# Gated cross-attention with MLP, then a top-2 mixture-of-experts layer

A Trainium2 kernel in Tile, and a series of changes to it. Each change is traced through the code, then its result is given.

Per batch the kernel normalises x, computes cross-attention of four head groups against the context, passes the result through an MLP and adds it to x with a gate. This part runs in `step(s)`, which interleaves maxima, scores, exponents and value sums with side work from `late`, with PE, Activation, DVE and SP in code order. Routing then picks two experts per token, and `run_tiles` works through tiles of 128 rows of one expert each: an indirect DMA gathers the rows, PE applies the expert's weights held in `w_all`, and a second indirect DMA scatters the results. The pieces of the shared expert fill gaps on PE, and tiles from index `SURE` on run inside `tc.If`. Waits between engines are generated from the access history of each tile, and rotating tiles get a slot at their first write.

## The inputs

The reference program's inputs, by name, type and shape:

~~~text
x: float32 [4, 512, 256]
ctx_768: float32 [4, 1601, 192]
g_xattn: float32 [1]
g_ffn: float32 [1]
L0_xattn_Wq: float32 [256, 256]
L0_xattn_bq: float32 [256]
L0_xattn_Wk: float32 [192, 256]
L0_xattn_bk: float32 [256]
L0_xattn_Wv: float32 [192, 256]
L0_xattn_bv: float32 [256]
L0_xattn_W1: float32 [256, 512]
L0_xattn_b1: float32 [512]
L0_xattn_W2: float32 [512, 256]
L0_xattn_b2: float32 [256]
L0_ffn_Wg_s: float32 [512, 256]
L0_ffn_Wu_s: float32 [512, 256]
L0_ffn_Wd_s: float32 [256, 512]
L0_ffn_Wg: float32 [8, 512, 256]
L0_ffn_Wu: float32 [8, 512, 256]
L0_ffn_Wd: float32 [8, 256, 512]
L0_ffn_Wr: float32 [8, 256]
L0_ffn_rb: float32 [8]
~~~

## The kernel

This version passes the check below. Parts that the changes do not touch are left out, as marked.

~~~python
import itertools
from contextlib import ExitStack
import concourse.bass as bass
import concourse.tile as tile
from concourse import mybir
from concourse.masks import make_identity, make_upper_triangular
from concourse._compat import with_exitstack
FP = mybir.dt.float32
AF = mybir.ActivationFunctionType
ALU = mybir.AluOpType
AX = mybir.AxisListType
PSUM = bass.MemoryType.PSUM
P = 128
EPS = 1e-5
HD = 16
HS = 32
HPG = P // HS
TOP = 2
I32 = mybir.dt.int32
U32 = mybir.dt.uint32
BF = mybir.dt.bfloat16
@with_exitstack
# ... lines 23 to 46 left out
):
    nc = tc.nc
    B, D, M = ctxT.shape
    NT, H = x.shape
    S = NT // B
    NTB = S // P
    G = wq.shape[1] // P
    NG = B * G
    NH = G * HPG
    KC = D // 2
    NKT = -(-M // P)
    NCH = 4
    CH = -(-M // NCH)
    chunks = [(c * CH, min(CH, M - c * CH)) for c in range(NCH)]
    NW = M // S
    assert S == NTB * P and NW * S < M and M - NW * S <= P and NTB * NW + 1 == NKT
    ktiles = [(t * P, min(P, M - t * P)) for t in range(NKT)]
    NE = wgT.shape[0]
    NR = NE - 1
    I = wgT.shape[2]
    NI = I // P
    NF = w1.shape[1] // P
    SCALE = 1.0 / HD**0.5
    const = ctx.enter_context(tc.tile_pool(name="const", bufs=1))
    resid = ctx.enter_context(tc.tile_pool(name="resid", bufs=1))
    ident = const.tile([P, P], FP, name="ident")
    make_identity(nc, ident)
    xs = []
    for b in range(B):
        xb = resid.tile([P, NTB, H], FP, name=f"xb{b}")
        xs.append(xb)
    def load_x(b):
        nc.sync.dma_start(
            out=xs[b], in_=x[b * S : (b + 1) * S, :].rearrange("(t p) h -> p t h", p=P)
        )
    x2T = resid.tile([P, 2, NT], FP, name="x2T")
    TILES = (TOP * NT + NR * (P - 1)) // P
    rows_x = tc.dram_tile([NT, H], FP, name="rows_x")
    rows_y = tc.dram_tile([TOP * NT, H], FP, name="rows_y")
    lgt = resid.tile([P, NT // P, NR], FP, name="lgt")
    def load_expert(e, w):
        nc.sync.dma_start(
            out=w[:, 0:2, :], in_=wgT[e].rearrange("(c p) i -> p c i", p=P)
        )
        nc.sync.dma_start(
            out=w[:, 2:4, :], in_=wuT[e].rearrange("(c p) i -> p c i", p=P)
        )
        nc.sync.dma_start(
            out=w[:, 4:6, :].rearrange("p c (k h) -> p (c k) h", h=H),
            in_=wdT[e].rearrange("(c p) h -> p c h", p=P),
        )
    gt = const.tile([P, 2], FP, name="gt")
    bq_t = const.tile([P, G], FP, name="bq_t")
    b1_t = const.tile([P, NF], FP, name="b1_t")
    rb_t = const.tile([P, NR], FP, name="rb_t")
    ord_t = const.tile([P, NR], FP, name="ord_t")
    wr_t = const.tile([P, 2, NR], FP, name="wr_t")
    w_sh = resid.tile([P, 6, I], FP, name="w_sh")
    last = ExitStack()
    p2 = last.enter_context(tc.tile_pool(name="p2", bufs=2))
    p1 = last.enter_context(tc.tile_pool(name="p1", bufs=1))
    w1_t = p1.tile([P, 2, NF * P], FP, name="w1_t")
    w2_t = p1.tile([P, NF, H], FP, name="w2_t")
    b2_t = p1.tile([P, H], FP, name="b2_t")
    xattn = ExitStack()
    sp2 = xattn.enter_context(tc.tile_pool(name="sp2", bufs=2, side="right"))
    sp1 = xattn.enter_context(tc.tile_pool(name="sp1", bufs=1, side="right"))
    esp = xattn.enter_context(tc.tile_pool(name="esp", bufs=10, side="right"))
    wq_t = sp1.tile([P, 2, G * P], FP, name="wq_t")
    wq_d = sp1.tile([P, 2, NH * HD], FP, name="wq_d")
    bq_d = sp1.tile([P, 2], FP, name="bq_d")
    wk_t = sp1.tile([KC + 1, 2, NH * HD], FP, name="wk_t")
    wv_t = sp1.tile([KC + 1, 2, G * P], FP, name="wv_t")
    ps_ms = ctx.enter_context(tc.tile_pool(name="ps_ms", bufs=1, space=PSUM))
    ps_av = ctx.enter_context(tc.tile_pool(name="ps_av", bufs=1, space=PSUM))
    ps_sc = xattn.enter_context(tc.tile_pool(name="ps_sc", bufs=3, space=PSUM))
    ps_mx = xattn.enter_context(tc.tile_pool(name="ps_mx", bufs=3, space=PSUM))
    ctx_t = sp1.tile([KC + 1, 2, M], FP, name="ctx_t")
    nc.vector.memset(ctx_t[KC : KC + 1, 1, :], 1.0)
    ks = [sp1.tile([P, M], FP, name=f"ks_{n}") for n in range(3)]
    qs = [sp1.tile([P, S], FP, name=f"qs_{n}") for n in range(2)]
    vs = [sp1.tile([P, NH, HS], FP, name=f"vs_{n}") for n in range(NKT + 2)]
    neg = sp1.tile([P, NTB, HPG, HS], FP, name="neg")
    for t in ks:
        nc.gpsimd.memset(t, 1.0)
    nc.gpsimd.memset(neg, 0.0)
    for n, t in enumerate(vs):
        engine = nc.gpsimd if n % 2 else nc.vector
        engine.memset(t[:, :, HD:], 1.0)
    def load_ctx(b, parts=((0, M),)):
        for o, n in parts:
            nc.sync.dma_start(
                out=ctx_t[:KC, :, o : o + n],
                in_=ctxT[b].rearrange("(c p) m -> p c m", p=KC)[:, :, o : o + n],
            )
    wk_slots = p1.tile([P, NF, S], FP, tag="hid", name="wk_slots")[: KC + 1, :2, :]
    def first_loads():
        nc.scalar.dma_start(out=wk_slots[:KC], in_=wk.rearrange("(c p) n -> p c n", p=KC))
        nc.sync.dma_start(
            out=wk_slots[KC : KC + 1, 1, :].rearrange("o (g p) -> o g p", p=P),
            in_=bk.rearrange("(o p) g -> o g p", o=1),
        )
        load_ctx(0, chunks[:2])
        load_x(0)
        load_ctx(0, chunks[2:])
        nc.sync.dma_start(out=wq_t, in_=wq.rearrange("(c p) n -> p c n", p=P))
        nc.scalar.dma_start(out=bq_t, in_=bq)
        nc.scalar.dma_start(out=gt, in_=gates.partition_broadcast(P))
        nc.scalar.dma_start(
            out=wv_t[KC : KC + 1, 1, :], in_=bv.rearrange("(o n) -> o n", o=1)
        )
        nc.sync.dma_start(out=wv_t[:KC], in_=wv.rearrange("(c p) n -> p c n", p=KC))
    def other_loads():
        for n in range(2):
            nc.sync.dma_start(
                out=bq_d[n * HPG * HD : (n + 1) * HPG * HD, :],
                in_=bq.rearrange("(j r) (h g) -> g j r h", r=HS, g=2)[n, :, :HD, :],
            )
        for b in range(1, B):
            load_x(b)
        for h in range(NH):
            nc.sync.dma_start(
                out=w1_t[h * HD % P : h * HD % P + HD, h * HD // P, :],
                in_=w1[h * HS : h * HS + HD, :],
            )
        nc.sync.dma_start(out=b1_t, in_=b1)
        nc.sync.dma_start(out=w2_t, in_=w2.rearrange("(c p) n -> p c n", p=P))
        nc.sync.dma_start(out=b2_t, in_=b2.partition_broadcast(P))
        nc.sync.dma_start(out=rb_t, in_=rb.partition_broadcast(P))
        nc.sync.dma_start(out=ord_t, in_=order.partition_broadcast(P))
        nc.sync.dma_start(out=wr_t, in_=wrT.rearrange("(c p) e -> p c e", p=P))
    tg = const.tile([P, 2], FP, name="tg")
    def ln_stats(mv, t, src):
        st = p2.tile([P, 6], FP, tag="bnst")
        nc.vector.bn_stats(st, src)
        nc.vector.bn_aggr(mv[:, t, :], st)
    mv1 = const.tile([P, NT // P, 2], FP, name="mv1")
    rstd1 = const.tile([P, NT // P], FP, name="rstd1")
    mv2 = const.tile([P, NT // P, 2], FP, name="mv2")
    rstd2 = const.tile([P, NT // P], FP, name="rstd2")
    xnT, qT, qA, mxs = {}, {}, {}, {}
    qd, kd, hid, oR, oS, oT, toks, ys = {}, {}, {}, {}, {}, {}, {}, {}
    def side():
        return ps_ms.tile([P, S], FP, tag="ms", name="ms")
    def rows(b):
        return slice(b * NTB, (b + 1) * NTB)
    def stats1(b, t):
        ln_stats(mv1, b * NTB + t, xs[b][:, t, :])
    def rstd_of(b, mv, rstd, engine):
        var = p2.tile([P, NTB], FP, tag="var")
        nc.vector.tensor_scalar(var, mv[:, rows(b), 1], EPS, None, ALU.add)
        first = p2.tile([P, NTB], I32, tag="first")
# ... lines 199 to 202 left out
        for n in range(3):
            sq = p2.tile([P, NTB], FP, tag="sq")
# ... lines 205 to 214 left out
    def apply(b, mv, rstd, engine):
        xn[b] = p2.tile([P, NTB, H], FP, tag="xn", name=f"xn_{b}")
        for t in range(NTB):
            tt = b * NTB + t
            engine.tensor_scalar(
                xn[b][:, t, :],
                xs[b][:, t, :],
                mv[:, tt, 0:1],
                rstd[:, tt : tt + 1],
                ALU.subtract,
                ALU.mult,
            )
    def turned(b, c, dst, ps):
        ps = side() if ps is None else ps
        for t in range(NTB):
            nc.tensor.transpose(
                ps[:, t * P : (t + 1) * P], xn[b][:, t, c * P : (c + 1) * P], ident
            )
        nc.scalar.copy(dst, ps)
    def make_xnT(b, c, ps=None):
        if c == 0:
            xnT[b] = sp1.tile([P, 2, S], FP, tag="xnT", name=f"xnT_{b}")
        turned(b, c, xnT[b][:, c, :], ps)
    def half_of(h):
        return slice(0, S) if h is None else slice(h * S // 2, (h + 1) * S // 2)
    def home_of(i):
        qT[i] = qs[i % 2]
        mxs[i] = sp2.tile([P, NTB, HPG, NCH], FP, tag="mxs", name=f"mxs_{i}")
    def first_q(i, ps=None):
        home_of(i)
        ps = side() if ps is None else ps
        for c in range(2):
            nc.tensor.matmul(
                ps,
                lhsT=wq_t[:, c, i * P : (i + 1) * P],
                rhs=xnT[0][:, c, :],
                start=(c == 0),
                stop=(c == 1),
            )
        nc.scalar.activation(qT[i], ps, AF.Identity, bias=bq_t[:, i : i + 1])
    def make_q(b, h2, h):
# ... lines 256 to 265 left out
        if not h:
            qd[b, h2] = sp1.tile([P, S], FP, tag="qd", name=f"qd_{b}_{h2}")
        nc.scalar.activation(
            qd[b, h2][:, n], ps[:, n], AF.Identity, bias=bq_d[:, h2 : h2 + 1]
        )
    def spread_q(i):
        b, g = divmod(i, G)
        home_of(i)
        for j in range(HPG):
            r = (g % 2 * HPG + j) * HD
            nc.sync.dma_start(
                out=qT[i][j * HS : j * HS + HD, :], in_=qd[b, g // 2][r : r + HD, :]
            )
    def make_k(b, h2, part, ps=None):
        if part == 0:
            kd[b, h2] = sp1.tile([P, M], FP, tag="kd", bufs=2, name=f"kd_{b}_{h2}")
        o, n = chunks[part]
        ps = side() if ps is None else ps
        for c in range(2):
            r = slice(0, KC + c)
            nc.tensor.matmul(
                ps[:, :n],
                lhsT=wk_t[r, c, h2 * P : (h2 + 1) * P],
                rhs=ctx_t[r, c, o : o + n],
                start=(c == 0),
                stop=(c == 1),
            )
        nc.scalar.copy(kd[b, h2][:, o : o + n], ps[:, :n])
    def spread(i, queues=(nc.sync,)):
        b, g = divmod(i, G)
        for j in range(HPG):
            r = (g % 2 * HPG + j) * HD
            queues[j % len(queues)].dma_start(
                out=ks[i % 3][j * HS : j * HS + HD, :], in_=kd[b, g // 2][r : r + HD, :]
            )
    def v_of(b, kt):
        return vs[(b * NKT + kt) % (NKT + 2)]
    def make_v(b, kt):
        o, n = ktiles[kt]
        ps = side()
        heads = wv_t.rearrange("p c (h d) -> p c h d", d=HS)
        for c in range(2):
            r = slice(0, KC + c)
            nc.tensor.matmul(
                ps[:n, : NH * HD],
                lhsT=ctx_t[r, c, o : o + n],
                rhs=heads[r, c, :, :HD],
                start=(c == 0),
                stop=(c == 1),
            )
        nc.scalar.copy(
            v_of(b, kt)[:n, :, :HD],
            ps[:n, : NH * HD].rearrange("p (h d) -> p h d", d=HD),
        )
    def slot_of(j):
        return slice(j * HS, (j + 1) * HS)
    REST = M - NW * S
    def maximum(i, u, j, ps, n=0):
        last = u == NTB * NW
        qb, c = (n, NW) if last else divmod(u, NW)
        nc.tensor.matmul(
            ps[:, n * REST : (n + 1) * REST] if last else ps,
            lhsT=qT[i][slot_of(j), qb * P : (qb + 1) * P],
            rhs=ks[i % 3][slot_of(j), c * S : min(c * S + S, M)],
            start=True,
            stop=True,
        )
    def reduce_max(i, u, j, ps):
        if u < NTB * NW:
            qb, c = divmod(u, NW)
            nc.vector.tensor_reduce(mxs[i][:, qb, j, c : c + 1], ps, AX.X, ALU.max)
        else:
            nc.vector.tensor_reduce(
                mxs[i][:, :, j, NW : NW + 1].rearrange("p t o -> p (t o)"),
                ps[:, : NTB * REST].rearrange("p (t k) -> p t k", k=REST),
                AX.X,
                ALU.max,
            )
    def run(burst):
        made = []
        for first, then, at, j, pool, tag in burst:
            made.append(pool.tile([P, S], FP, tag=tag, name=tag))
            first(*at, j, made[-1])
        for n in range(1, NTB):
            for (first, then, at, j, pool, tag), ps in zip(burst, made):
                if first is maximum and at[1] == NTB * NW:
                    first(*at, j, ps, n)
        return [lambda b=b, ps=ps: b[1](*b[2], b[3], ps) for b, ps in zip(burst, made)]
    def negate(i):
        nc.vector.tensor_reduce(
            neg[:, :, :, HD : HD + 1].rearrange("p t j o -> p (t j o)"),
            mxs[i].rearrange("p t j c -> p (t j) c"),
            AX.X,
            ALU.max,
            negate=True,
        )
    negT = {}
    def turn_neg(i):
        negT[i] = side()
        for t in range(NTB):
            nc.tensor.transpose(
                negT[i][:, t * P : (t + 1) * P],
                neg[:, t].rearrange("p j d -> p (j d)"),
                ident,
            )
    def qA_add(i):
        qA[i] = sp2.tile([P, S], FP, tag="qA", name=f"qA_{i}")
        nc.vector.tensor_tensor(qA[i], qT[i], negT[i], ALU.add)
    def score(i, kt, j, ps):
        o, n = ktiles[kt]
        r = slot_of(j)
        nc.tensor.matmul(
            ps[:n, :], lhsT=ks[i % 3][r, o : o + n], rhs=qA[i][r, :], start=True, stop=True
        )
    es, avs = {}, {}
    def exponent(i, kt, j, ps):
        n = ktiles[kt][1]
        es[(i * NKT + kt) % 2, j] = esp.tile([P, S], FP, tag="es", name="es")
        nc.scalar.activation(es[(i * NKT + kt) % 2, j][:n], ps[:n], AF.Exp, scale=SCALE)
    av = {}
    def add_values(i, kt, h=None):
        b, g = divmod(i, G)
        if kt == 0:
            av[i] = ps_av.tile([P, S], FP, tag="av", name=f"av_{i}")
# ... lines 390 to 399 left out
        if kt == NKT - 1 and h != 0:
            avs[i] = p2.tile([P, S], FP, tag="avs", name=f"avs_{i}")
            nc.vector.tensor_copy(avs[i], av[i])
    def collect(i):
        b, g = divmod(i, G)
        if g % 2 == 0:
            oR[b] = p1.tile([P, S], FP, tag="oR", name=f"oR_{i}")
            oS[b] = p1.tile([P, S], FP, tag="oS", name=f"oS_{i}")
        for j in range(HPG):
            r = (g % 2 * HPG + j) * HD
            for n, to in enumerate((oR[b], oS[b])):
                o = j * HS + n * HD
                nc.sync.dma_start(out=to[r : r + HD, :], in_=avs[i][o : o + HD, :])
    LOTS = 8
    def divide(b, h2, t):
        if h2 == t == 0:
            oT[b] = p1.tile([P, 2, S], FP, tag="oT", name=f"oT_{b}")
        n = slice(t * S // LOTS, (t + 1) * S // LOTS)
        nc.vector.reciprocal(oS[b][:, n], oS[b][:, n])
        nc.vector.tensor_tensor(oT[b][:, h2, n], oR[b][:, n], oS[b][:, n], ALU.mult)
    def normalize(i):
        b, g = divmod(i, G)
        if g == 2:
            toks[b] = p1.tile([P, NTB, P], FP, tag="oS", name=f"toks_{b}")
# ... lines 424 to 429 left out
        rec = p2.tile([P, NTB, HPG, 1], FP, tag="rec")
# ... lines 431 to 442 left out
    def make_oT(b):
        ps = side()
        for t in range(NTB):
            nc.tensor.transpose(ps[:, t * P : (t + 1) * P], toks[b][:, t, :], ident)
        nc.scalar.copy(oT[b][:, 1, :], ps)
    def mlp_in(b, f, h=None):
        if f == 0 and not h:
            hid[b] = p1.tile([P, NF, S], FP, tag="hid", name=f"hid_{b}")
# ... lines 451 to 461 left out
    def mlp_out(b, t, h=None):
# ... lines 463 to 472 left out
        if not h:
            ys[b, t] = p2.tile([P, H], FP, tag="y", name=f"y_{b}_{t}")
        nc.vector.tensor_tensor(ys[b, t][:, n], ps[:, n], b2_t[:, n], ALU.add)
    def residual(b, t):
        xt = xs[b][:, t, :]
        nc.vector.scalar_tensor_tensor(xt, ys[b, t], tg[:, 0:1], xt, ALU.mult, ALU.add)
        ln_stats(mv2, b * NTB + t, xt)
    def route(b, part):
        if part == 0:
            nc.sync.dma_start(
# ... lines 483 to 506 left out
    LAST = NG * NKT - 1
    late = {s: [] for s in range(-2, LAST + 1)}
    large = set()
    def put(where, i, kt, work, *args):
        if where is late and work not in (spread, spread_q, collect, divide, load_ctx, load_expert, stats1, rstd_of, apply, residual):
            large.add(i * NKT + kt)
        where[i * NKT + kt].append(lambda: work(*args))
    def put_all(i, kts, pieces):
        for kt, piece in zip(kts, pieces, strict=True):
            put(late, i, kt, *piece)
    for b in range(B):
# ... lines 518 to 530 left out
        if b:
# ... lines 532 to 538 left out
            put(late, i + 1, 11, rstd_of, b - 1, mv2, rstd2, nc.gpsimd)
            put(late, i + 1, 11, apply, b - 1, mv2, rstd2, nc.gpsimd)
            put_all(i + 2, (8, 9, 10, 12), [(route, b - 1, n) for n in range(4)])
        put_all(i + 2, range(2, 2 + LOTS), [(divide, b, 0, t) for t in range(LOTS)])
        if nb:
            put(late, i, 4, load_ctx, nb)
            for t in range(NTB):
                put(late, i, 6 + t, stats1, nb, t)
            put(late, i + 1, 3, rstd_of, nb, mv1, rstd1, nc.gpsimd)
            put(late, i + 1, 3, apply, nb, mv1, rstd1, nc.gpsimd)
            if not b:
                put(late, i + 1, 8, load_expert, 0, w_sh)
            put_all(i + 2, range(NCH), [(make_k, nb, 0, part) for part in range(NCH)])
            put(late, i + 2, NCH - 1, spread, i + 4)
            put_all(i + 2, (4, 5), [(make_xnT, nb, c) for c in range(2)])
            put_all(i + 2, (6, 7), [(make_q, nb, 0, h) for h in range(2)])
            put(late, i + 2, 7, spread_q, i + 4)
            put(late, i + 3, 0, spread, i + 5)
            put(late, i + 3, 2, spread_q, i + 5)
            vals = [(make_v, nb, kt) for kt in range(NKT)]
            put_all(i + 1, (12,), vals[:1])
            put_all(i + 3, [kt for kt in range(NKT) if kt != NKT - 2], vals[1:])
    for kt in range(NKT - NCH, NKT):
        put(late, 0, kt - (NKT - NCH) - 2, make_v, 0, kt)
    def step(s):
        scores = divmod(s + 1, NKT) if 0 <= s + 1 <= LAST else None
        mi, u = divmod(s + 2, NKT)
        maxima = (mi + 1, u) if mi + 1 < NG else None
        turning = u == 0 and mi < NG
        halves = maxima and s > 0 and s % NKT and s not in large
        if turning:
            negate(mi)
        for half in range(2):
            burst = []
            for n in range(2):
                if scores and not maxima and not half:
                    burst.append((score, exponent, scores, 2 * n, ps_sc, "sc"))
                    burst.append((score, exponent, scores, 2 * n + 1, ps_mx, "mx"))
                if scores and maxima:
                    burst.append((score, exponent, scores, 2 * half + n, ps_sc, "sc"))
                if maxima:
                    burst.append((maximum, reduce_max, maxima, 2 - 2 * half + n, ps_mx, "mx"))
            empty = run(burst)
            if half and turning:
                qA_add(mi)
            for bank in empty:
                bank()
            if not half:
                if s >= 0:
                    add_values(*divmod(s, NKT), 0 if halves else None)
                if turning:
                    turn_neg(mi)
        if halves:
            add_values(*divmod(s, NKT), 1)
        for work in late[s]:
            work()
    with tc.manual_schedule(
        engines={
            mybir.EngineType.PE,
            mybir.EngineType.Activation,
            mybir.EngineType.DVE,
            mybir.EngineType.SP,
        }
    ):
        first_loads()
        for c in range(2):
            r = slice(0, KC + c)
            nc.scalar.copy(
                wk_t[r, c, :].rearrange("p (h d) -> p h d", d=HD),
                wk_slots[r, c, :].rearrange("p (h d) -> p h d", d=HS)[:, :, :HD],
            )
        for t in range(NTB):
            stats1(0, t)
        rstd_of(0, mv1, rstd1, nc.vector)
        apply(0, mv1, rstd1, nc.vector)
        for part in range(NCH):
            pool, tag = (ps_mx, "mx") if part == NCH - 1 else (ps_sc, "sc")
            make_k(0, 0, part, ps=pool.tile([P, S], FP, tag=tag, name="k0"))
        spread(0, (nc.sync, nc.scalar, nc.sync, nc.sync))
        make_k(0, 1, 0)
        for c in range(2):
            make_xnT(0, c, ps_mx.tile([P, S], FP, tag="mx", name="xnT0"))
        first_q(0, ps_sc.tile([P, S], FP, tag="sc", name="q0"))
        spread(1)
        for u in range(NKT):
            banks = [(ps_mx, "mx") if j % 2 else (ps_sc, "sc") for j in range(HPG)]
            for bank in run([(maximum, reduce_max, (0, u), j, *banks[j]) for j in range(HPG)]):
                bank()
            if u == 0:
                first_q(1)
            elif u < NCH:
                make_k(0, 1, u)
            else:
# ... lines 632 to 644 left out
    w_pool = ctx.enter_context(tc.tile_pool(name="w_pool", bufs=1, side="right"))
    up_pool = ctx.enter_context(tc.tile_pool(name="up_pool", bufs=2, side="right"))
    ps_g = ctx.enter_context(tc.tile_pool(name="ps_g", bufs=2, space=PSUM))
    ps_u = ctx.enter_context(tc.tile_pool(name="ps_u", bufs=2, space=PSUM))
    ps_o = ctx.enter_context(tc.tile_pool(name="ps_o", bufs=2, space=PSUM))
    w_all = w_pool.tile([P, NR, 6, I], FP, name="w_all")
# ... lines 651 to 653 left out
    def shared_pieces(b):
        hT, gp = {}, {}
        def half(f, ps, off):
            for c in range(2):
                nc.tensor.matmul(
                    ps,
                    lhsT=w_sh[:, off + c, f * P : (f + 1) * P],
                    rhs=x2T[:, c, b * S : (b + 1) * S],
                    start=(c == 0),
                    stop=(c == 1),
                )
        def gate(f):
            gp[f] = ps_g.tile([P, S], FP, tag="g", name="gp")
            half(f, gp[f], 0)
        def up(f):
            ps = ps_u.tile([P, S], FP, tag="u", name="up")
            half(f, ps, 2)
            sg = up_pool.tile([P, S], FP, tag="sg")
            nc.scalar.activation(sg, gp[f], AF.Silu)
            hT[f] = up_pool.tile([P, S], FP, tag="hT", name=f"hT_{b}_{f}", bufs=6)
            nc.vector.tensor_tensor(hT[f], sg, ps, ALU.mult)
        def down(t):
            op = ps_o.tile([P, H], FP, tag="o", name="op")
            for f in range(NI):
                nc.tensor.matmul(
                    op,
                    lhsT=hT[f][:, t * P : (t + 1) * P],
                    rhs=wd_sh[:, f, :],
                    start=(f == 0),
                    stop=(f == NI - 1),
                )
            xt = xs[b][:, t, :]
            nc.vector.scalar_tensor_tensor(xt, op, tg[:, 1:2], xt, ALU.mult, ALU.add)
        for f in range(NI):
            yield lambda: gate(f)
            yield lambda: up(f)
        for t in range(NTB):
            yield lambda: down(t)
    shared = (piece for b in range(B) for piece in shared_pieces(b))
    def fill(n):
        for _ in range(n):
            next(shared)()
    with tc.manual_schedule(engines={mybir.EngineType.PE}):
# ... lines 697 to 710 left out
        for part in range(4):
            if part < 3:
                fill(1)
            route(B - 1, part)
    last.close()
    moe = ctx.enter_context(tc.tile_pool(name="moe", bufs=1, reuse_waits="tile"))
    work = ctx.enter_context(tc.tile_pool(name="work", bufs=2, reuse_waits="tile"))
    NTT = NT // P
    NJ = TOP * NTT
    shp = [P, NTT, NR]
    triu = moe.tile([P, P], FP, name="triu")
    make_upper_triangular(nc, triu, 1.0, diag=False)
    ones = moe.tile([P, P], FP, name="ones")
    nc.gpsimd.memset(ones, 1.0)
    steps_i = moe.tile([P, P], I32, name="steps_i")
    nc.gpsimd.iota(steps_i, pattern=[[1, P]], base=0, channel_multiplier=0)
    steps = moe.tile([P, P], FP, name="steps")
    nc.vector.tensor_copy(steps, steps_i)
    pair_i = moe.tile([P, NJ, 2], I32, name="pair_i")
    nc.gpsimd.iota(pair_i[:, :, 0], pattern=[[1, NJ]], base=-NJ, channel_multiplier=0)
    nc.gpsimd.iota(pair_i[:, :, 1], pattern=[[0, NJ]], base=0, channel_multiplier=1)
    pair = moe.tile([P, NJ, 2], BF, name="pair")
    nc.vector.tensor_copy(pair, pair_i)
    xg = [moe.tile([P, H], FP, name=f"xg_{n}") for n in range(4)]
    for t in xg:
        nc.gpsimd.memset(t, 0.0)
    prob = moe.tile(shp, FP, name="prob")
    picks = [moe.tile(shp, FP, name=f"pick{k}") for k in range(TOP)]
    cws = [moe.tile([P, NTT], FP, name=f"cw{k}") for k in range(TOP)]
    tile_e = moe.tile([1, TILES], I32, name="tile_e")
    tiles_used = moe.tile([1, 1], I32, name="tiles_used")
    place = moe.tile([P, NJ], FP, name="place")
    at_tile = moe.tile([P, NJ], FP, name="at_tile")
    at_row = moe.tile([P, NJ], FP, name="at_row")
    dest = moe.tile([P, TILES], U32, name="dest")
    token = moe.tile([P, TILES], U32, name="token")
    hits = moe.tile(shp, FP, name="hits")
    both = moe.tile(shp, FP, name="both")
    def choose():
        ordb = ord_t.unsqueeze(1).to_broadcast(shp)
        nc.scalar.activation(prob, lgt, AF.Sigmoid)
        left = moe.tile(shp, FP, name="left")
        top = moe.tile([P, NTT, 1], FP, name="top")
        top2 = top.rearrange("p t o -> p (t o)")
        def first_best(dst, src):
            nc.vector.tensor_reduce(top2, src, AX.X, ALU.max)
            nc.vector.tensor_tensor(hits, src, top.to_broadcast(shp), ALU.is_equal)
            nc.vector.tensor_tensor(hits, hits, ordb, ALU.mult)
            nc.vector.tensor_reduce(top2, hits, AX.X, ALU.max)
            nc.vector.tensor_tensor(dst, ordb, top.to_broadcast(shp), ALU.is_equal)
# ... lines 761 to 764 left out
    def find_places():
        flat = both.rearrange("p t e -> p (t e)")
        before = ps_ms.tile([P, S], FP, tag="ms", name="before")[:, : NTT * NR]
        nc.tensor.matmul(before, lhsT=triu, rhs=flat, start=True, stop=True)
        total = ps_av.tile([P, S], FP, tag="av", name="total")[:, : NTT * NR]
        nc.tensor.matmul(total, lhsT=ones, rhs=flat, start=True, stop=True)
        tot = moe.tile(shp, FP, name="tot")
        nc.vector.tensor_copy(tot.rearrange("p t e -> p (t e)"), total)
        acc = [moe.tile(shp, FP, name=f"acc{k}") for k in range(2)]
# ... lines 774 to 783 left out
        full = moe.tile(wide, FP, name="full")
        marks = moe.tile([P, NTT], FP, name="marks")
# ... lines 786 to 792 left out
        used = moe.tile([P, NR], FP, name="used")
        nc.vector.tensor_reduce(used, full, AX.X, ALU.add)
        ends = [moe.tile([P, NR], FP, name=f"ends{k}") for k in range(2)]
# ... lines 796 to 801 left out
        base = moe.tile([P, NR], FP, name="base")
        nc.vector.tensor_tensor(base, end, used, ALU.subtract)
        nc.vector.tensor_scalar(base, base, float(P), None, ALU.mult)
        row = moe.tile(shp, FP, name="row")
# ... lines 806 to 826 left out
        past = moe.tile(owner, FP, name="past")
        nc.vector.tensor_tensor(
            past,
            end[0:1].unsqueeze(1).to_broadcast(owner),
            steps[0:1, :TILES].unsqueeze(2).to_broadcast(owner),
            ALU.is_le,
        )
        te = moe.tile([1, TILES], FP, name="te")
        nc.vector.tensor_reduce(te, past, AX.X, ALU.add)
        nc.vector.tensor_scalar(tile_e, te, float(NR - 1), None, ALU.min)
        nc.vector.tensor_copy(tiles_used, end[0:1, NR - 1 : NR])
    PART = 8
    whose = {}
    def invert(part):
        js = slice(part * PART, (part + 1) * PART)
        if part == 0:
            whose[0] = ps_av.tile([P, S], FP, tag="av", name="whose")[:, : 2 * TILES]
        rows_of = [P, PART, P]
        tiles_of = [P, PART, TILES]
        both_of = [P, PART, 2, TILES]
        in_row = work.tile(rows_of, BF, tag="in_row", bufs=3, name="in_row")
        nc.vector.tensor_tensor(
            in_row,
            at_row[:, js].unsqueeze(2).to_broadcast(rows_of),
            steps.unsqueeze(1).to_broadcast(rows_of),
            ALU.is_equal,
        )
        in_tile = work.tile(tiles_of, BF, tag="in_tile", name="in_tile")
        nc.vector.tensor_tensor(
            in_tile,
            at_tile[:, js].unsqueeze(2).to_broadcast(tiles_of),
            steps[:, :TILES].unsqueeze(1).to_broadcast(tiles_of),
            ALU.is_equal,
        )
        values = work.tile(both_of, BF, tag="values", name="values")
        nc.vector.tensor_tensor(
            values,
            in_tile.unsqueeze(2).to_broadcast(both_of),
            pair[:, js].unsqueeze(3).to_broadcast(both_of),
            ALU.mult,
        )
        for j in range(PART):
            at = part * PART + j
            nc.tensor.matmul(
                whose[0],
                lhsT=in_row[:, j, :],
                rhs=values[:, j].rearrange("p k t -> p (k t)"),
                start=(at == 0),
                stop=(at == NJ - 1),
            )
    def addresses():
        d = moe.tile([P, TILES], FP, name="dest_f")
        nc.vector.tensor_scalar(d, whose[0][:, :TILES], float(P), float(NJ * P), ALU.mult, ALU.add)
        nc.vector.tensor_tensor(d, d, whose[0][:, TILES:], ALU.add)
        nc.vector.tensor_copy(dest, d)
        second = moe.tile([P, TILES], FP, name="second")
        nc.vector.tensor_scalar(second, d, float(NT), None, ALU.is_ge)
        nc.vector.scalar_tensor_tensor(d, second, -float(NT), d, ALU.mult, ALU.add)
        nc.vector.tensor_copy(token, d)
    def weights():
        for k in range(TOP):
            nc.vector.tensor_tensor(hits, picks[k], prob, ALU.mult)
            nc.vector.tensor_reduce(cws[k], hits, AX.X, ALU.add)
            nc.vector.tensor_scalar(cws[k], cws[k], tg[:, 1:2], None, ALU.mult)
    w_flat = w_all.rearrange("p e c i -> p (e c i)")
    owners = {}
    xT = {}
    hid2 = {}
    hT2 = {}
    def fetch(i):
        if i < TILES:
            nc.gpsimd.indirect_dma_start(
                out=xg[i % 4],
                out_offset=None,
                in_=rows_x,
                in_offset=bass.IndirectOffsetOnAxis(ap=token[:, i : i + 1], axis=0),
                bounds_check=NT - 1,
                oob_is_err=False,
            )
    def take(i):
        ps = ps_ms.tile([P, S], FP, tag="ms", name="tx")[:, :H].rearrange(
            "p (c n) -> p c n", n=P
        )
        for c in range(2):
            nc.tensor.transpose(ps[:, c, :], xg[i % 4][:, c * P : (c + 1) * P], ident)
        xT[i] = work.tile([P, 2, P], FP, tag="xT", name=f"xT_{i}")
        nc.scalar.copy(xT[i], ps)
    def half(i, ps, off):
        for c in range(2):
            nc.tensor.matmul(
                ps,
                lhsT=xT[i][:, c, :],
                rhs=w_flat[:, bass.ds(owners[i] + (off + c) * I, I)],
                start=(c == 0),
                stop=(c == 1),
            )
    def turn(i):
        ps = ps_av.tile([P, S], FP, tag="av", name="th").rearrange("p (f n) -> p f n", n=P)
        for f in range(NI):
            nc.tensor.transpose(ps[:, f, :], hid2[i][:, f * P : (f + 1) * P], ident)
        hT2[i] = work.tile([P, NI, P], FP, tag="hT2", name=f"hT2_{i}")
        nc.scalar.copy(hT2[i], ps)
    def give(i):
        ps = ps_o.tile([P, H], FP, tag="o", name="y_ps")
        for f in range(NI):
            nc.tensor.matmul(
                ps,
                lhsT=hT2[i][:, f, :],
                rhs=w_flat[:, bass.ds(owners[i] + 4 * I + f * H, H)],
                start=(f == 0),
                stop=(f == NI - 1),
            )
        y = work.tile([P, H], FP, tag="y", bufs=3)
        nc.vector.tensor_copy(y, ps)
        ins = nc.gpsimd.indirect_dma_start(
            out=rows_y,
            out_offset=bass.IndirectOffsetOnAxis(ap=dest[:, i : i + 1], axis=0),
            in_=y,
            in_offset=None,
            bounds_check=TOP * NT - 1,
            oob_is_err=False,
        )
        tc.declare_no_dep(ins.ins, group="results", reason="the rows of different pairs differ")
        tc.add_to_no_dep_group("results", ins.ins)
    def own(i):
        e = nc.tensor.value_load(tile_e[0:1, i : i + 1], min_val=0, max_val=NR - 1)
        owners[i] = nc.tensor.snap(e * (6 * I))
    def run_tiles(first, end):
        for i in range(first, end):
            own(i)
            gp = ps_g.tile([P, I], FP, tag="g", name="gp")
            half(i, gp, 0)
            if i > first:
                turn(i - 1)
            up = ps_u.tile([P, I], FP, tag="u", name="up")
            half(i, up, 2)
            sg = work.tile([P, I], FP, tag="sg")
            nc.scalar.activation(sg, gp, AF.Silu)
            hid2[i] = work.tile([P, I], FP, tag="hid2", name=f"hid2_{i}")
            nc.vector.tensor_tensor(hid2[i], sg, up, ALU.mult)
            if i + 1 < end:
                take(i + 1)
            fetch(i + 3)
            if i > first:
                give(i - 1)
            if i == SURE - 2:
                n_used.append(nc.values_load(tiles_used, min_val=0, max_val=TILES))
    n_used = []
    SURE = TOP * NT // P + NR // 2 - 1
    with tc.manual_schedule(engines={mybir.EngineType.PE, mybir.EngineType.Pool}):
        choose()
        fill(5)
        find_places()
        fill(6)
        for part in range(NJ // PART):
            invert(part)
            fill(1)
        addresses()
        for i in range(3):
            fetch(i)
        weights()
        fill(3)
        take(0)
        run_tiles(0, SURE)
        fill(2)
        turn(SURE - 1)
        fill(1)
        give(SURE - 1)
    with tc.If(n_used[0] > SURE):
        with tc.manual_schedule(engines={mybir.EngineType.PE, mybir.EngineType.Pool}):
            take(SURE)
            run_tiles(SURE, TILES)
            turn(TILES - 1)
            give(TILES - 1)
    with tc.manual_schedule(
        engines={mybir.EngineType.PE, mybir.EngineType.DVE, mybir.EngineType.Pool}
    ):
        yk = {}
        for b in range(B):
            for k in range(TOP):
# ... lines 1007 to 1009 left out
                r = k * NT + b * S
                nc.sync.dma_start(
                    out=yk[b, k],
                    in_=rows_y[r : r + S, :].rearrange("(t p) h -> p t h", p=P),
                )
        def store(b, t):
            r = b * S + (t - 1) * P
            nc.sync.dma_start(
                out=out[r : r + 2 * P, :].rearrange("(t p) h -> p t h", p=P),
                in_=xs[b][:, t - 1 : t + 1, :],
            )
        def weight(b, t, k):
            return cws[k][:, b * NTB + t : b * NTB + t + 1]
        def add(b, t, k):
            xt = xs[b][:, t, :]
            nc.vector.scalar_tensor_tensor(
                xt, yk[b, k][:, t, :], weight(b, t, k), xt, ALU.mult, ALU.add
            )
            if t % 2 and k == TOP - 1:
                store(b, t)
        adds = iter([(b, t, k) for b in range(B) for t in range(NTB) for k in range(TOP)])
        def adding(n):
            for at in itertools.islice(adds, n):
                add(*at)
# ... lines 1034 to 1043 left out
def _laid_out(inputs):
# ... lines 1045 to 1048 left out
    n = nh * HS
    def slots(w, fill=0.0):
        w = w.reshape(-1, nh, HD)
        s = np.zeros((w.shape[0], nh, HS), f)
        s[:, :, :HD] = w
        s[:, :, HD] = fill
        return s.reshape(-1, n)
    def columns(v):
        return v.reshape(-1, P).T
# ... lines 1058 to 1064 left out
    def experts(shared, routed):
        return np.concatenate([a[shared][None], a[routed]]).transpose(0, 2, 1)
# ... lines 1067 to 1088 left out
def kernel(**inputs):
# ... lines 1090 to 1094 left out
    for name, v in _laid_out(inputs).items():
        v = np.ascontiguousarray(v)
        arrays[f"in_{name}"] = v
        args.append(
            nc.dram_tensor(f"in_{name}", v.shape, mybir.dt.from_np(v.dtype), kind="ExternalInput").ap()
# ... lines 1100 to 1102 left out
    args.append(nc.dram_tensor("out", flat, FP, kind="ExternalOutput").ap())
# ... lines 1104 to 1108 left out
~~~

## The check

Each version is built for the chip and then run in the instruction-level simulator with its race detector on. The run must end, and the outputs must be finite and agree with the reference within bounds. A version can fail by a data race (a PSUM bank conflict among them), a semaphore race, a deadlock, NaN or inf, wrong values, a read of memory that it has not written, or a refusal by the build. The simulator fills memory that was never written with NaN and refuses most reads of bytes that still belong to an earlier tile. Tile gives a tile its slot at its first write; tiles of one tag take their slots in the order in which the code first writes them, while other ready work may be reordered; a deadlock over slots is found when the kernel is built.

## Change 1, to the kernel above

~~~diff
--- before.py
+++ after.py
@@ -601,11 +601,13 @@
         }
     ):
         first_loads()
+        warm = ps_av.tile([P, S], FP, tag="av", name="warm")
+        for n in range(4):
+            nc.tensor.matmul(warm, lhsT=ks[0][:, :P], rhs=ks[0][:, :S], start=True, stop=True)
         for c in range(2):
-            r = slice(0, KC + c)
             nc.scalar.copy(
-                wk_t[r, c, :].rearrange("p (h d) -> p h d", d=HD),
-                wk_slots[r, c, :].rearrange("p (h d) -> p h d", d=HS)[:, :, :HD],
+                wk_t[:, c, :].rearrange("p (h d) -> p h d", d=HD),
+                wk_slots[:, c, :].rearrange("p (h d) -> p h d", d=HS)[:, :, :HD],
             )
         for t in range(NTB):
             stats1(0, t)
~~~

The change adds four `warm` matmuls on `ks[0]` into the `av` bank after `first_loads`, and lets both `wk_t` copies span all `KC + 1` partitions. Two things are to be checked: whether every element of `wk_slots` that the widened copies read has been written, and whether `warm` gives up the single `av` slot before `av_0` is first written.

`wk_slots` is the slice `[: KC + 1, :2, :]` of a new tile. `first_loads` writes it in two pieces: `wk_slots[:KC]` fills rows 0 to KC - 1 of both planes, and `wk_slots[KC : KC + 1, 1, :]` fills row KC of plane 1 with `bk`. Row KC of plane 0 is in neither piece. The old `r = slice(0, KC + c)` ended the copy for c = 0 at KC rows. The new one reads `wk_slots[:, c, :]`, which is KC + 1 rows for either c, so at c = 0 `nc.scalar.copy` reads NH * HD unwritten elements. A chip would not be harmed: `make_k` still slices `wk_t` with its own `r`, and the stray row enters no matmul.

The tag `av` has one slot. Four `warm` matmuls on the memset `ks[0]` are its only accessors until `add_values` first writes `av_0` in `step(0)`, later in the fixed PE order. That slot is free in time. The read in the widened copy is refused.

Verdict: it reads memory that it has not written, or goes out of bounds.

Result: the version read memory that it had not written, or went out of bounds.

~~~text
RuntimeError: Attempt to read data for sbuf tensor wk_slots_160 (id: 50) accessed memory that's partially uninitialized
~~~

## Change 2, to the kernel above

~~~diff
--- before.py
+++ after.py
@@ -670,7 +670,7 @@
             half(f, ps, 2)
             sg = up_pool.tile([P, S], FP, tag="sg")
             nc.scalar.activation(sg, gp[f], AF.Silu)
-            hT[f] = up_pool.tile([P, S], FP, tag="hT", name=f"hT_{b}_{f}", bufs=6)
+            hT[f] = up_pool.tile([P, S], FP, tag="hT", name=f"hT_{b}_{f}", bufs=5)
             nc.vector.tensor_tensor(hT[f], sg, ps, ALU.mult)
         def down(t):
             op = ps_o.tile([P, H], FP, tag="o", name="op")
@@ -844,7 +844,7 @@
         rows_of = [P, PART, P]
         tiles_of = [P, PART, TILES]
         both_of = [P, PART, 2, TILES]
-        in_row = work.tile(rows_of, BF, tag="in_row", bufs=3, name="in_row")
+        in_row = work.tile(rows_of, BF, tag="in_row", name="in_row")
         nc.vector.tensor_tensor(
             in_row,
             at_row[:, js].unsqueeze(2).to_broadcast(rows_of),
@@ -891,7 +891,7 @@
     w_flat = w_all.rearrange("p e c i -> p (e c i)")
     owners = {}
     xT = {}
-    hid2 = {}
+    held = {}
     hT2 = {}
     def fetch(i):
         if i < TILES:
@@ -911,27 +911,33 @@
             nc.tensor.transpose(ps[:, c, :], xg[i % 4][:, c * P : (c + 1) * P], ident)
         xT[i] = work.tile([P, 2, P], FP, tag="xT", name=f"xT_{i}")
         nc.scalar.copy(xT[i], ps)
+    def hold(i):
+        if i < TILES:
+            held[i] = work.tile([P, 4, I], FP, tag="held", name=f"held_{i}")
+            flat = held[i].rearrange("p c i -> p (c i)")
+            for engine, copy, o in (
+                (nc.vector, nc.vector.tensor_copy, 0),
+                (nc.scalar, nc.scalar.copy, 2 * I),
+            ):
+                e = engine.value_load(tile_e[0:1, i : i + 1], min_val=0, max_val=NR - 1)
+                at = engine.snap(e * (6 * I))
+                copy(flat[:, o : o + 2 * I], w_flat[:, bass.ds(at + o, 2 * I)])
     def half(i, ps, off):
-        for c in range(2):
-            nc.tensor.matmul(
-                ps,
-                lhsT=xT[i][:, c, :],
-                rhs=w_flat[:, bass.ds(owners[i] + (off + c) * I, I)],
-                start=(c == 0),
-                stop=(c == 1),
-            )
-    def turn(i):
-        ps = ps_av.tile([P, S], FP, tag="av", name="th").rearrange("p (f n) -> p f n", n=P)
         for f in range(NI):
-            nc.tensor.transpose(ps[:, f, :], hid2[i][:, f * P : (f + 1) * P], ident)
-        hT2[i] = work.tile([P, NI, P], FP, tag="hT2", name=f"hT2_{i}")
-        nc.scalar.copy(hT2[i], ps)
+            for c in range(2):
+                nc.tensor.matmul(
+                    ps[:, f * P : (f + 1) * P],
+                    lhsT=held[i][:, off + c, f * P : (f + 1) * P],
+                    rhs=xT[i][:, c, :],
+                    start=(c == 0),
+                    stop=(c == 1),
+                )
     def give(i):
         ps = ps_o.tile([P, H], FP, tag="o", name="y_ps")
         for f in range(NI):
             nc.tensor.matmul(
                 ps,
-                lhsT=hT2[i][:, f, :],
+                lhsT=hT2[i][:, f * P : (f + 1) * P],
                 rhs=w_flat[:, bass.ds(owners[i] + 4 * I + f * H, H)],
                 start=(f == 0),
                 stop=(f == NI - 1),
@@ -956,17 +962,16 @@
             own(i)
             gp = ps_g.tile([P, I], FP, tag="g", name="gp")
             half(i, gp, 0)
-            if i > first:
-                turn(i - 1)
             up = ps_u.tile([P, I], FP, tag="u", name="up")
             half(i, up, 2)
             sg = work.tile([P, I], FP, tag="sg")
             nc.scalar.activation(sg, gp, AF.Silu)
-            hid2[i] = work.tile([P, I], FP, tag="hid2", name=f"hid2_{i}")
-            nc.vector.tensor_tensor(hid2[i], sg, up, ALU.mult)
+            hT2[i] = work.tile([P, I], FP, tag="hT2", name=f"hT2_{i}")
+            nc.vector.tensor_tensor(hT2[i], sg, up, ALU.mult)
             if i + 1 < end:
                 take(i + 1)
             fetch(i + 3)
+            hold(i + 2)
             if i > first:
                 give(i - 1)
             if i == SURE - 2:
@@ -985,18 +990,24 @@
         for i in range(3):
             fetch(i)
         weights()
+    every = {
+        mybir.EngineType.PE,
+        mybir.EngineType.Activation,
+        mybir.EngineType.DVE,
+        mybir.EngineType.Pool,
+    }
+    with tc.manual_schedule(engines=every):
+        for i in range(2):
+            hold(i)
         fill(3)
         take(0)
         run_tiles(0, SURE)
-        fill(2)
-        turn(SURE - 1)
-        fill(1)
+        fill(3)
         give(SURE - 1)
     with tc.If(n_used[0] > SURE):
-        with tc.manual_schedule(engines={mybir.EngineType.PE, mybir.EngineType.Pool}):
+        with tc.manual_schedule(engines=every):
             take(SURE)
             run_tiles(SURE, TILES)
-            turn(TILES - 1)
             give(TILES - 1)
     with tc.manual_schedule(
         engines={mybir.EngineType.PE, mybir.EngineType.DVE, mybir.EngineType.Pool}
~~~

The change copies each tile's gate and up weights into rotating `held` tiles, computes the hidden layer transposed without `turn`, and fixes the order on four engines. Two things are to be checked: whether `held` tiles written before `tc.If` keep their slots until their reads inside it, and whether `half` lays out `gp` and `up` as `give` slices `hT2`.

`work` has `bufs=2`, so the tag `held` has two slots. `run_tiles(0, SURE)` calls `hold(i + 2)` after `half` of tile i, and its last two calls fill `held[SURE]` and `held[SURE + 1]`, which occupy both slots. Their matmuls stand inside `tc.If(n_used[0] > SURE)`. A slot is released after all accessors of its tile, and an If block is scheduled as one unit, so a tile filled outside and read inside is released only when the block has ended. Inside, tile SURE runs `half` and then `hold(SURE + 2)`, whose `nc.vector.tensor_copy` is the first write of a third tile. That copy waits for a slot, both slots wait for the end of the block, and the block cannot end without the copy. The circle is closed.

`half` puts hidden unit `f * P + p` of row n at partition p, column `f * P + n`, for `gp` and `up` alike. `give` slices block f of `hT2[i]` with units on partitions. The layout fits, but the build stops at the slots.

Verdict: it deadlocks.

Result: the version deadlocked.

~~~text
DeadlockException: Deadlock detected!
Tile held_37_12004 (needed by I-12024, InstTensorCopy from kernel.py::924) is waiting for a slot of tag 'held' of pool 'work' (bufs=2); all of that tag's slots are held by held_35_11818, held_36_11897.
If the tiles on a line above must be live at the same time, raise bufs= for their tag or give some of them another tag.
  line 1115, in kernel: with tile.TileContext(nc) as tc:
~~~

## Change 3, to the kernel above

~~~diff
--- before.py
+++ after.py
@@ -670,7 +670,7 @@
             half(f, ps, 2)
             sg = up_pool.tile([P, S], FP, tag="sg")
             nc.scalar.activation(sg, gp[f], AF.Silu)
-            hT[f] = up_pool.tile([P, S], FP, tag="hT", name=f"hT_{b}_{f}", bufs=6)
+            hT[f] = up_pool.tile([P, S], FP, tag="hT", name=f"hT_{b}_{f}", bufs=5)
             nc.vector.tensor_tensor(hT[f], sg, ps, ALU.mult)
         def down(t):
             op = ps_o.tile([P, H], FP, tag="o", name="op")
@@ -844,7 +844,7 @@
         rows_of = [P, PART, P]
         tiles_of = [P, PART, TILES]
         both_of = [P, PART, 2, TILES]
-        in_row = work.tile(rows_of, BF, tag="in_row", bufs=3, name="in_row")
+        in_row = work.tile(rows_of, BF, tag="in_row", name="in_row")
         nc.vector.tensor_tensor(
             in_row,
             at_row[:, js].unsqueeze(2).to_broadcast(rows_of),
@@ -891,7 +891,7 @@
     w_flat = w_all.rearrange("p e c i -> p (e c i)")
     owners = {}
     xT = {}
-    hid2 = {}
+    held = {}
     hT2 = {}
     def fetch(i):
         if i < TILES:
@@ -911,27 +911,33 @@
             nc.tensor.transpose(ps[:, c, :], xg[i % 4][:, c * P : (c + 1) * P], ident)
         xT[i] = work.tile([P, 2, P], FP, tag="xT", name=f"xT_{i}")
         nc.scalar.copy(xT[i], ps)
+    def hold(i):
+        if i < TILES:
+            held[i] = work.tile([P, 4, I], FP, tag="held", name=f"held_{i}")
+            flat = held[i].rearrange("p c i -> p (c i)")
+            for engine, copy, o in (
+                (nc.vector, nc.vector.tensor_copy, 0),
+                (nc.scalar, nc.scalar.copy, 2 * I),
+            ):
+                e = engine.value_load(tile_e[0:1, i : i + 1], min_val=0, max_val=NR - 1)
+                at = engine.snap(e * (6 * I))
+                copy(flat[:, o : o + 2 * I], w_flat[:, bass.ds(at + o, 2 * I)])
     def half(i, ps, off):
-        for c in range(2):
-            nc.tensor.matmul(
-                ps,
-                lhsT=xT[i][:, c, :],
-                rhs=w_flat[:, bass.ds(owners[i] + (off + c) * I, I)],
-                start=(c == 0),
-                stop=(c == 1),
-            )
-    def turn(i):
-        ps = ps_av.tile([P, S], FP, tag="av", name="th").rearrange("p (f n) -> p f n", n=P)
         for f in range(NI):
-            nc.tensor.transpose(ps[:, f, :], hid2[i][:, f * P : (f + 1) * P], ident)
-        hT2[i] = work.tile([P, NI, P], FP, tag="hT2", name=f"hT2_{i}")
-        nc.scalar.copy(hT2[i], ps)
+            for c in range(2):
+                nc.tensor.matmul(
+                    ps[:, f * P : (f + 1) * P],
+                    lhsT=held[i][:, off + c, f * P : (f + 1) * P],
+                    rhs=xT[i][:, c, :],
+                    start=(c == 0),
+                    stop=(c == 1),
+                )
     def give(i):
         ps = ps_o.tile([P, H], FP, tag="o", name="y_ps")
         for f in range(NI):
             nc.tensor.matmul(
                 ps,
-                lhsT=hT2[i][:, f, :],
+                lhsT=hT2[i][:, f * P : (f + 1) * P],
                 rhs=w_flat[:, bass.ds(owners[i] + 4 * I + f * H, H)],
                 start=(f == 0),
                 stop=(f == NI - 1),
@@ -956,17 +962,16 @@
             own(i)
             gp = ps_g.tile([P, I], FP, tag="g", name="gp")
             half(i, gp, 0)
-            if i > first:
-                turn(i - 1)
             up = ps_u.tile([P, I], FP, tag="u", name="up")
             half(i, up, 2)
             sg = work.tile([P, I], FP, tag="sg")
             nc.scalar.activation(sg, gp, AF.Silu)
-            hid2[i] = work.tile([P, I], FP, tag="hid2", name=f"hid2_{i}")
-            nc.vector.tensor_tensor(hid2[i], sg, up, ALU.mult)
+            hT2[i] = work.tile([P, I], FP, tag="hT2", name=f"hT2_{i}")
+            nc.vector.tensor_tensor(hT2[i], sg, up, ALU.mult)
             if i + 1 < end:
                 take(i + 1)
             fetch(i + 3)
+            hold(i + 2)
             if i > first:
                 give(i - 1)
             if i == SURE - 2:
@@ -984,19 +989,18 @@
         addresses()
         for i in range(3):
             fetch(i)
+        for i in range(2):
+            hold(i)
         weights()
         fill(3)
         take(0)
         run_tiles(0, SURE)
-        fill(2)
-        turn(SURE - 1)
-        fill(1)
+        fill(3)
         give(SURE - 1)
     with tc.If(n_used[0] > SURE):
         with tc.manual_schedule(engines={mybir.EngineType.PE, mybir.EngineType.Pool}):
             take(SURE)
             run_tiles(SURE, TILES)
-            turn(TILES - 1)
             give(TILES - 1)
     with tc.manual_schedule(
         engines={mybir.EngineType.PE, mybir.EngineType.DVE, mybir.EngineType.Pool}
~~~

The change copies gate and up weights into rotating `held` tiles and drops `turn`, with only PE and Pool in manual order. Two things are to be checked: whether the two-engine writes of `held` get slots without deadlock while DVE and Activation work may be reordered, and whether `held` tiles filled before `tc.If` stay valid for `half` inside it.

Each `hold` writes one tile from two engines: the vector copy fills columns 0 to 2 * I, the scalar copy the rest. Before the block at most two such tiles are live. `held[i + 2]` needs the slot of `held[i]`, whose readers are the matmuls of `half` for tile i. These stand earlier in the code and wait for neither copy of `hold(i + 2)`. First writes of one tag keep code order, so reordering on DVE and Activation cannot let a later tile take the slot. Up to the block the rotation advances.

The calls at i = SURE - 2 and i = SURE - 1 fill `held[SURE]` and `held[SURE + 1]`, which `half` reads only inside `tc.If`. The block is scheduled as a unit, and the release of a tile filled outside and read inside follows all its accessors, hence the whole block. Both slots stay taken. Within the block `hold(SURE + 2)` asks for a third: the copy waits for a release, the release for the block's end, the block's end for the copy. The build deadlocks on `held`.

Verdict: it deadlocks.

Result: the version deadlocked.

~~~text
DeadlockException: Deadlock detected!
Tile held_37_12001 (needed by I-12021, InstTensorCopy from kernel.py::924) is waiting for a slot of tag 'held' of pool 'work' (bufs=2); all of that tag's slots are held by held_35_11815, held_36_11894.
If the tiles on a line above must be live at the same time, raise bufs= for their tag or give some of them another tag.
  line 1108, in kernel: with tile.TileContext(nc) as tc:
~~~

## Change 4, to the kernel above

~~~diff
--- before.py
+++ after.py
@@ -670,7 +670,7 @@
             half(f, ps, 2)
             sg = up_pool.tile([P, S], FP, tag="sg")
             nc.scalar.activation(sg, gp[f], AF.Silu)
-            hT[f] = up_pool.tile([P, S], FP, tag="hT", name=f"hT_{b}_{f}", bufs=6)
+            hT[f] = up_pool.tile([P, S], FP, tag="hT", name=f"hT_{b}_{f}", bufs=5)
             nc.vector.tensor_tensor(hT[f], sg, ps, ALU.mult)
         def down(t):
             op = ps_o.tile([P, H], FP, tag="o", name="op")
@@ -731,6 +731,7 @@
     nc.gpsimd.iota(pair_i[:, :, 1], pattern=[[0, NJ]], base=0, channel_multiplier=1)
     pair = moe.tile([P, NJ, 2], BF, name="pair")
     nc.vector.tensor_copy(pair, pair_i)
+    held = [moe.tile([P, 4, I], FP, name=f"held_{n}") for n in range(2)]
     xg = [moe.tile([P, H], FP, name=f"xg_{n}") for n in range(4)]
     for t in xg:
         nc.gpsimd.memset(t, 0.0)
@@ -844,7 +845,7 @@
         rows_of = [P, PART, P]
         tiles_of = [P, PART, TILES]
         both_of = [P, PART, 2, TILES]
-        in_row = work.tile(rows_of, BF, tag="in_row", bufs=3, name="in_row")
+        in_row = work.tile(rows_of, BF, tag="in_row", name="in_row")
         nc.vector.tensor_tensor(
             in_row,
             at_row[:, js].unsqueeze(2).to_broadcast(rows_of),
@@ -891,7 +892,6 @@
     w_flat = w_all.rearrange("p e c i -> p (e c i)")
     owners = {}
     xT = {}
-    hid2 = {}
     hT2 = {}
     def fetch(i):
         if i < TILES:
@@ -911,27 +911,32 @@
             nc.tensor.transpose(ps[:, c, :], xg[i % 4][:, c * P : (c + 1) * P], ident)
         xT[i] = work.tile([P, 2, P], FP, tag="xT", name=f"xT_{i}")
         nc.scalar.copy(xT[i], ps)
+    def hold(i):
+        if i < TILES:
+            flat = held[i % 2].rearrange("p c i -> p (c i)")
+            for engine, copy, o in (
+                (nc.vector, nc.vector.tensor_copy, 0),
+                (nc.scalar, nc.scalar.copy, 2 * I),
+            ):
+                e = engine.value_load(tile_e[0:1, i : i + 1], min_val=0, max_val=NR - 1)
+                at = engine.snap(e * (6 * I))
+                copy(flat[:, o : o + 2 * I], w_flat[:, bass.ds(at + o, 2 * I)])
     def half(i, ps, off):
-        for c in range(2):
-            nc.tensor.matmul(
-                ps,
-                lhsT=xT[i][:, c, :],
-                rhs=w_flat[:, bass.ds(owners[i] + (off + c) * I, I)],
-                start=(c == 0),
-                stop=(c == 1),
-            )
-    def turn(i):
-        ps = ps_av.tile([P, S], FP, tag="av", name="th").rearrange("p (f n) -> p f n", n=P)
         for f in range(NI):
-            nc.tensor.transpose(ps[:, f, :], hid2[i][:, f * P : (f + 1) * P], ident)
-        hT2[i] = work.tile([P, NI, P], FP, tag="hT2", name=f"hT2_{i}")
-        nc.scalar.copy(hT2[i], ps)
+            for c in range(2):
+                nc.tensor.matmul(
+                    ps[:, f * P : (f + 1) * P],
+                    lhsT=held[i % 2][:, off + c, f * P : (f + 1) * P],
+                    rhs=xT[i][:, c, :],
+                    start=(c == 0),
+                    stop=(c == 1),
+                )
     def give(i):
         ps = ps_o.tile([P, H], FP, tag="o", name="y_ps")
         for f in range(NI):
             nc.tensor.matmul(
                 ps,
-                lhsT=hT2[i][:, f, :],
+                lhsT=hT2[i][:, f * P : (f + 1) * P],
                 rhs=w_flat[:, bass.ds(owners[i] + 4 * I + f * H, H)],
                 start=(f == 0),
                 stop=(f == NI - 1),
@@ -956,17 +961,16 @@
             own(i)
             gp = ps_g.tile([P, I], FP, tag="g", name="gp")
             half(i, gp, 0)
-            if i > first:
-                turn(i - 1)
             up = ps_u.tile([P, I], FP, tag="u", name="up")
             half(i, up, 2)
             sg = work.tile([P, I], FP, tag="sg")
             nc.scalar.activation(sg, gp, AF.Silu)
-            hid2[i] = work.tile([P, I], FP, tag="hid2", name=f"hid2_{i}")
-            nc.vector.tensor_tensor(hid2[i], sg, up, ALU.mult)
+            hT2[i] = work.tile([P, I], FP, tag="hT2", name=f"hT2_{i}")
+            nc.vector.tensor_tensor(hT2[i], sg, up, ALU.mult)
             if i + 1 < end:
                 take(i + 1)
             fetch(i + 3)
+            hold(i + 2)
             if i > first:
                 give(i - 1)
             if i == SURE - 2:
@@ -985,18 +989,24 @@
         for i in range(3):
             fetch(i)
         weights()
+    every = {
+        mybir.EngineType.PE,
+        mybir.EngineType.Activation,
+        mybir.EngineType.DVE,
+        mybir.EngineType.Pool,
+    }
+    with tc.manual_schedule(engines=every):
+        for i in range(2):
+            hold(i)
         fill(3)
         take(0)
         run_tiles(0, SURE)
-        fill(2)
-        turn(SURE - 1)
-        fill(1)
+        fill(3)
         give(SURE - 1)
     with tc.If(n_used[0] > SURE):
-        with tc.manual_schedule(engines={mybir.EngineType.PE, mybir.EngineType.Pool}):
+        with tc.manual_schedule(engines=every):
             take(SURE)
             run_tiles(SURE, TILES)
-            turn(TILES - 1)
             give(TILES - 1)
     with tc.manual_schedule(
         engines={mybir.EngineType.PE, mybir.EngineType.DVE, mybir.EngineType.Pool}
~~~

The change copies gate and up weights into two fixed `held` buffers, computes the hidden layer transposed without `turn`, and orders four engines manually. Two things are to be checked: whether `hold(i + 2)` overwrites `held[i % 2]` only after the matmuls of `half` for tile `i`, including across `tc.If`, and whether `hT2` has the layout that `give` reads.

`held_0` and `held_1` are separate tiles of `moe`, so no slot has to be released between tiles. Iteration i issues the matmuls of `half` on `held[i % 2]` and after them `hold(i + 2)`, which writes the same buffer since (i + 2) % 2 equals i % 2. The access history makes both copies wait for those matmuls, and `half` of tile i + 2 wait for both copies. Each wait points back in code order, so four fixed orders close no circle. The last calls before `tc.If` fill tiles SURE and SURE + 1; the block reads each buffer before it overwrites it, and `if i < TILES` ends the chain.

In `half`, hidden units lie on partitions and gathered rows on columns: block f fills columns `f * P` onward. Its c = 0 and c = 1 matmuls both come before those of block f + 1 in PE's order, and the Trainium skill's page "PSUM — Partial Sum Buffer" states that a group's first matmul clears status bits, not data. `give` contracts block f of `hT2` with the down weights at `4 * I + f * H`, the same units.

Verdict: it passes the check.

Result: the version passed the check.

## Change 5, to the kernel above

~~~diff
--- before.py
+++ after.py
@@ -75,10 +75,14 @@
     for b in range(B):
         xb = resid.tile([P, NTB, H], FP, name=f"xb{b}")
         xs.append(xb)
-    def load_x(b):
-        nc.sync.dma_start(
-            out=xs[b], in_=x[b * S : (b + 1) * S, :].rearrange("(t p) h -> p t h", p=P)
-        )
+    def load_x(b, parts=1):
+        n = NTB // parts
+        for k in range(parts):
+            r = b * S + k * n * P
+            nc.sync.dma_start(
+                out=xs[b][:, k * n : (k + 1) * n, :],
+                in_=x[r : r + n * P, :].rearrange("(t p) h -> p t h", p=P),
+            )
     x2T = resid.tile([P, 2, NT], FP, name="x2T")
     TILES = (TOP * NT + NR * (P - 1)) // P
     rows_x = tc.dram_tile([NT, H], FP, name="rows_x")
@@ -115,7 +119,8 @@
     wq_t = sp1.tile([P, 2, G * P], FP, name="wq_t")
     wq_d = sp1.tile([P, 2, NH * HD], FP, name="wq_d")
     bq_d = sp1.tile([P, 2], FP, name="bq_d")
-    wk_t = sp1.tile([KC + 1, 2, NH * HD], FP, name="wk_t")
+    bk_d = sp1.tile([P, 2], FP, name="bk_d")
+    wk_t = sp1.tile([KC, 2, NH * HD], FP, name="wk_t")
     wv_t = sp1.tile([KC + 1, 2, G * P], FP, name="wv_t")
     ps_ms = ctx.enter_context(tc.tile_pool(name="ps_ms", bufs=1, space=PSUM))
     ps_av = ctx.enter_context(tc.tile_pool(name="ps_av", bufs=1, space=PSUM))
@@ -127,7 +132,9 @@
     qs = [sp1.tile([P, S], FP, name=f"qs_{n}") for n in range(2)]
     vs = [sp1.tile([P, NH, HS], FP, name=f"vs_{n}") for n in range(NKT + 2)]
     neg = sp1.tile([P, NTB, HPG, HS], FP, name="neg")
-    for t in ks:
+    nc.gpsimd.memset(ks[0][:, :S], 1.0)
+    nc.gpsimd.memset(ks[0][:, S:], 1.0)
+    for t in ks[1:]:
         nc.gpsimd.memset(t, 1.0)
     nc.gpsimd.memset(neg, 0.0)
     for n, t in enumerate(vs):
@@ -139,17 +146,20 @@
                 out=ctx_t[:KC, :, o : o + n],
                 in_=ctxT[b].rearrange("(c p) m -> p c m", p=KC)[:, :, o : o + n],
             )
-    wk_slots = p1.tile([P, NF, S], FP, tag="hid", name="wk_slots")[: KC + 1, :2, :]
+    wk_slots = p1.tile([P, NF, S], FP, tag="hid", name="wk_slots")[:KC, :2, :]
+    def without_gaps(dst, src, queue):
+        for n in range(2):
+            queue.dma_start(
+                out=dst[n * HPG * HD : (n + 1) * HPG * HD, :],
+                in_=src.rearrange("(j r) (h g) -> g j r h", r=HS, g=2)[n, :, :HD, :],
+            )
     def first_loads():
-        nc.scalar.dma_start(out=wk_slots[:KC], in_=wk.rearrange("(c p) n -> p c n", p=KC))
-        nc.sync.dma_start(
-            out=wk_slots[KC : KC + 1, 1, :].rearrange("o (g p) -> o g p", p=P),
-            in_=bk.rearrange("(o p) g -> o g p", o=1),
-        )
+        nc.scalar.dma_start(out=wk_slots, in_=wk.rearrange("(c p) n -> p c n", p=KC))
+        load_x(0, 2)
         load_ctx(0, chunks[:2])
-        load_x(0)
+        nc.sync.dma_start(out=wq_t, in_=wq.rearrange("(c p) n -> p c n", p=P))
         load_ctx(0, chunks[2:])
-        nc.sync.dma_start(out=wq_t, in_=wq.rearrange("(c p) n -> p c n", p=P))
+        without_gaps(bk_d, bk, nc.scalar)
         nc.scalar.dma_start(out=bq_t, in_=bq)
         nc.scalar.dma_start(out=gt, in_=gates.partition_broadcast(P))
         nc.scalar.dma_start(
@@ -157,11 +167,7 @@
         )
         nc.sync.dma_start(out=wv_t[:KC], in_=wv.rearrange("(c p) n -> p c n", p=KC))
     def other_loads():
-        for n in range(2):
-            nc.sync.dma_start(
-                out=bq_d[n * HPG * HD : (n + 1) * HPG * HD, :],
-                in_=bq.rearrange("(j r) (h g) -> g j r h", r=HS, g=2)[n, :, :HD, :],
-            )
+        without_gaps(bq_d, bq, nc.sync)
         for b in range(1, B):
             load_x(b)
         for h in range(NH):
@@ -282,21 +288,22 @@
         o, n = chunks[part]
         ps = side() if ps is None else ps
         for c in range(2):
-            r = slice(0, KC + c)
             nc.tensor.matmul(
                 ps[:, :n],
-                lhsT=wk_t[r, c, h2 * P : (h2 + 1) * P],
-                rhs=ctx_t[r, c, o : o + n],
+                lhsT=wk_t[:, c, h2 * P : (h2 + 1) * P],
+                rhs=ctx_t[:KC, c, o : o + n],
                 start=(c == 0),
                 stop=(c == 1),
             )
-        nc.scalar.copy(kd[b, h2][:, o : o + n], ps[:, :n])
-    def spread(i, queues=(nc.sync,)):
+        nc.scalar.activation(
+            kd[b, h2][:, o : o + n], ps[:, :n], AF.Identity, bias=bk_d[:, h2 : h2 + 1]
+        )
+    def spread(i, queues=(nc.sync,), part=slice(0, M)):
         b, g = divmod(i, G)
         for j in range(HPG):
             r = (g % 2 * HPG + j) * HD
             queues[j % len(queues)].dma_start(
-                out=ks[i % 3][j * HS : j * HS + HD, :], in_=kd[b, g // 2][r : r + HD, :]
+                out=ks[i % 3][j * HS : j * HS + HD, part], in_=kd[b, g // 2][r : r + HD, part]
             )
     def v_of(b, kt):
         return vs[(b * NKT + kt) % (NKT + 2)]
@@ -558,8 +565,8 @@
             vals = [(make_v, nb, kt) for kt in range(NKT)]
             put_all(i + 1, (12,), vals[:1])
             put_all(i + 3, [kt for kt in range(NKT) if kt != NKT - 2], vals[1:])
-    for kt in range(NKT - NCH, NKT):
-        put(late, 0, kt - (NKT - NCH) - 2, make_v, 0, kt)
+    for n, kt in enumerate(range(NKT - NCH - 1, NKT)):
+        put(late, 0, n - 2, make_v, 0, kt)
     def step(s):
         scores = divmod(s + 1, NKT) if 0 <= s + 1 <= LAST else None
         mi, u = divmod(s + 2, NKT)
@@ -601,11 +608,13 @@
         }
     ):
         first_loads()
+        warm = ps_av.tile([P, S], FP, tag="av", name="warm")
+        for n in range(4):
+            nc.tensor.matmul(warm, lhsT=ks[0][:, :P], rhs=ks[0][:, :S], start=True, stop=True)
         for c in range(2):
-            r = slice(0, KC + c)
             nc.scalar.copy(
-                wk_t[r, c, :].rearrange("p (h d) -> p h d", d=HD),
-                wk_slots[r, c, :].rearrange("p (h d) -> p h d", d=HS)[:, :, :HD],
+                wk_t[:, c, :].rearrange("p (h d) -> p h d", d=HD),
+                wk_slots[:, c, :].rearrange("p (h d) -> p h d", d=HS)[:, :, :HD],
             )
         for t in range(NTB):
             stats1(0, t)
~~~

The change moves the key bias from a `wk_t` row to `bk_d`, adds `warm` matmuls, splits and reorders first loads, and shifts late `make_v` calls. Two things are to be checked: whether `bk_d` holds each `kd` partition's bias before `make_k` reads it, and whether every `v_of(0, kt)` is written before `add_values` reads it.

`without_gaps` writes 64 partitions by 2 columns for n = 0 and n = 1: `bk_d[n * 64 + j * 16 + r, h]` takes `bk[j * 32 + r, 2 * h + n]`. Group g = 2 * h + n keeps head j in `kd[b, g // 2]` from row `(g % 2 * HPG + j) * HD`, which is n * 64 + j * 16. Partition and column agree, and all 128 by 2 elements are written. The activation in `make_k` reads `bk_d`, so it waits until both DMAs have landed. `wk_t` and `wk_slots` now end at KC rows, all loaded.

`add_values(0, kt)` runs in `step(kt)`. The loop puts kt = NKT - 5 + n at `late[n - 2]` for five n, so each write precedes its read by NKT - 3 steps. `ctx_t` still holds batch 0, since `load_ctx` of the next batch comes no earlier than `late[4]`. Lower kt are made in code that no hunk touches. `warm` reads only memset columns of `ks[0]`, and PE finishes it before `step(0)` needs the `av` slot.

Verdict: it passes the check.

Result: the version passed the check.
